# A change to a kernel

A Trainium2 kernel in raw Bass. Each change is traced through the code before it is run; then its result is given, and at the end why.

## The inputs

From the reference program:

~~~python
kernel_name = 'mk_seq_preln_d2_jaxref_r8_0fda52'
~~~

The reference program's inputs, by name, type and shape:

~~~text
L0_attn_x: float32 [2, 1024, 128]
L0_attn_norm_attn_w: float32 [128]
L0_attn_Wq: float32 [128, 128]
L0_attn_Wk: float32 [128, 32]
L0_attn_Wv: float32 [128, 32]
L0_attn_Wo: float32 [128, 128]
L0_attn_qn_w: float32 [8]
L0_attn_kn_w: float32 [8]
L0_attn_ssm_norm_w: float32 [128]
L0_attn_Wx: float32 [128, 320]
L0_attn_Wdt: float32 [64, 128]
L0_attn_bdt: float32 [128]
L0_attn_A_log: float32 [128, 128]
L0_attn_Dp: float32 [128]
L0_attn_Wsel: float32 [128, 128]
L0_attn_bsel: float32 [128]
L0_attn_sel_gate: float32 [128]
L0_attn_Wimp: float32 [128, 128]
L0_attn_bimp: float32 [128]
L0_attn_Wg: float32 [128, 128]
L0_attn_bg: float32 [128]
L0_attn_Wout: float32 [128, 128]
L0_attn_norm_ffn_w: float32 [128]
L0_attn_W1: float32 [128, 1024]
L0_attn_W2: float32 [512, 128]
L0_ffn_scores: float32 [512, 8]
L0_ffn_expert_weights: float32 [512, 2]
L0_ffn_expert_indices: int32 [512, 2]
L0_ffn_w1: float32 [8, 128, 512]
L0_ffn_w2: float32 [8, 512, 128]
L0_ffn_bias: float32 [128]
L1_attn_W_dq: float32 [32, 128]
L1_attn_W_uq: float32 [128, 32]
L1_attn_W_dkv: float32 [32, 128]
L1_attn_W_uk: float32 [128, 32]
L1_attn_W_uv: float32 [128, 32]
L1_attn_W_o: float32 [128, 128]
L1_ffn_w_r1: float32 [128, 32]
L1_ffn_b_r1: float32 [32]
L1_ffn_w_r2: float32 [32, 8]
L1_ffn_b_r2: float32 [8]
L1_ffn_w_h1: float32 [128, 32]
L1_ffn_b_h1: float32 [32]
L1_ffn_w_h2: float32 [32, 1]
L1_ffn_b_h2: float32 [1]
L1_ffn_expert_w1: float32 [8, 256, 64]
L1_ffn_expert_b1: float32 [8, 64]
L1_ffn_expert_w2: float32 [8, 64, 384]
L1_ffn_expert_b2: float32 [8, 384]
L1_ffn_w_s1: float32 [256, 64]
L1_ffn_b_s1: float32 [64]
L1_ffn_w_s2: float32 [64, 384]
L1_ffn_b_s2: float32 [384]
L1_ffn_shared_weight: float32 []
L1_ffn_w_f1: float32 [128, 256]
L1_ffn_b_f1: float32 [256]
L1_ffn_w_f2: float32 [256, 128]
L1_ffn_b_f2: float32 [128]
L1_ffn_integration_weight: float32 [128]
L1_ffn_mu: float32 [128]
~~~

## The kernel

This version passes the check below. Parts that the changes do not touch are left out, as marked.

~~~python
import numpy as np
import concourse.bass as bass
from concourse import mybir
from contextlib import ExitStack, contextmanager
F32 = mybir.dt.float32
BF16 = mybir.dt.bfloat16
I32 = mybir.dt.int32
ALU = mybir.AluOpType
ACT = mybir.ActivationFunctionType
AX = mybir.AxisListType
D = 128
BATCH, SEQ = 2, 1024
T = BATCH * SEQ
BLK = 512
NBLK = T // BLK
TILE = 128
NT = T // TILE
HEADS, KV, HD = 16, 4, 8
GROUPS = 4
N_STATE = 128
R_DT = 64
FF0 = 512
EXPERTS = 8
MOE_T = 512
EH = 64
BIG = 1.0e30
COLS = ["norm_attn_w", "ssm_norm_w", "bdt", "Dp", "bsel", "sel_gate", "bimp", "bg", "norm_ffn_w", "qn", "kn",
# ... lines 28 to 30 left out
MATS = {"ident": 128, "center": 128, "rot": 128, "mean128": 1, "stat_c": 32, "stat_q": 32, "stat_k": 32,
# ... lines 32 to 42 left out
class Core:
    def __init__(self, nc, ctx):
        self.nc, self.ctx = nc, ctx
        self.sem_ctx, self.sems, self.stale = ctx, [], []
        pairs = [ctx.enter_context(nc.psum_tensor(f"banks{2 * i}_{2 * i + 1}", [128, 2, BLK], F32)) for i in range(4)]
        self.pair = [p[:, :, :] for p in pairs]
# ... lines 49 to 51 left out
        self.cols = self.sb("cols", [128, len(COLS)])
        self.x = self.sb("x", [128, T])
        self.hn = self.sb("hn", [128, T])
    def sb(self, name, shape, dt=F32, ctx=None):
        return (ctx or self.ctx).enter_context(self.nc.sbuf_tensor(name, shape, dt))
    def sem(self, name):
        s = self.sem_ctx.enter_context(self.nc.semaphore(name))
        self.sems.append(s)
        return s
# ... lines 61 to 63 left out
        ctx = ExitStack()
# ... lines 65 to 73 left out
        for ctx, _ in self.stale:
# ... lines 75 to 80 left out
    def m(self, name, rows=128, lo=0, n=None):
        o = MOFF[name] + lo
        return self.mats[0:rows, o:o + (MATS[name] - lo if n is None else n)]
    def m_at(self, name, rows, cols=None):
        o = MOFF[name]
        cols = cols or slice(0, MATS[name])
# ... lines 87 to 92 left out
def linker(eng, sem):
    n = [0]
    def link(ins):
        n[0] += 1
        ins.then_inc(sem, 1)
# ... lines 98 to 101 left out
def sl(i, w=BLK):
    return slice(i * w, (i + 1) * w)
Q_ORDER = [0, 0, 0, 1, 1, 1, 2, 2, 2]
K_ORDER = [0, 1, 2] * 3
def attention(k, tag, q_lin, k_lin, k_heads, v, causal, attn_t, front, units, tok=None, residual=False,
# ... lines 107 to 113 left out
    KROWS = MROW + 3
    QT = SEQ // TILE
    UNITS = 2 * GROUPS
    CONSTS = 3 if causal else 1
    RING = 3
    with ExitStack() as ctx:
# ... lines 120 to 160 left out
        for place in range(2 * NE):
# ... lines 162 to 180 left out
        mparts_ready = [k.sem(f"{tag}_mparts_ready{h}") for h in range(2)]
# ... lines 182 to 189 left out
        normed = k.sem(f"{tag}_normed")
        own_dve = k.sem(f"{tag}_own_dve")
        own_norm = k.sem(f"{tag}_own_norm")
        final_turned = k.sem(f"{tag}_final_turned")
        final_copied = k.sem(f"{tag}_final_copied")
        vst = [k.sb(f"{tag}_vst{i}", [128, QT, nk, 32], F32, ctx) for i in range(2)]
        vst_cleared = k.sem(f"{tag}_vst_cleared")
# ... lines 197 to 202 stand in the diff
            eng.dma_start(ka[i % RING][HD * j:HD * j + HD, :, :], k_lin[K_ORDER[j], :, heads, sl(b, SEQ)])\
                .then_inc(loaded[i % 2], 16)
        with nc.Block() as block:
            @block.sync
            def _(sp):
                def load_part(i, p):
                    g, b = units[i]
                    if i == first_of[b]:
                        sp.wait_ge(front.sent[b][p], 32)
# ... lines 212 to 218 left out
                    for j in range(9):
                        if K_ORDER[j] == p:
                            load_k(sp, i, j)
                        if Q_ORDER[j] == p:
                            sp.dma_start(qa[i % RING][HD * j:HD * j + HD, :, :],
                                         q_lin[Q_ORDER[j], :, 4 * g:4 * g + 4, sl(b, SEQ)]).then_inc(loaded[i % 2], 16)
# ... lines 225 to 232 left out
                def mirror(i):
# ... lines 234 to 237 left out
                    sp.dma_start(ku[i % 2][64:128, :, :], ka[i % RING][0:64, :, BLK:SEQ]).then_inc(mirrored[i % 2], 16)
# ... lines 239 to 260 left out
            def _(pool):
# ... lines 262 to 264 left out
                nc.gpsimd.tensor_copy(ident_b[:, :], k.m("ident")).then_inc(const_ready, 1)
# ... lines 266 to 277 left out
            def _(pe):
                def kj(j):
                    return 0 if shared else j
                def max_unit(i, n):
# ... lines 282 to 286 left out
                    for lo in range(0, w, BLK):
# ... lines 288 to 293 left out
                        ins = nc.tensor.matmul(out[:, lo:hi], lhs, rhs, start=True, stop=not diag)
                        if diag:
                            ins = nc.tensor.matmul(out[:, w - TILE:w], ident_b[:, :], mask_qk[:, :], start=False,
                                                   stop=True)
                    ins.then_inc(max_scored, 1)
                def turn_max(i, half):
                    pe.wait_ge(mparts_ready[half], i + 1)
                    if i > 0:
                        pe.wait_ge(normed, 2 * i - 1 + half)
# ... lines 303 to 307 left out
                def exp_unit(i, s):
# ... lines 309 to 315 left out
                    for jj in range(2):
# ... lines 317 to 321 left out
                        ins = nc.tensor.matmul(out[:, c0:BLK], ka[i % RING][0:KROWS, kj(j), sl(kt, TILE)],
                                               qa[i % RING][0:KROWS, j, qb * BLK + c0:(qb + 1) * BLK], start=True,
                                               stop=not diag)
                        if diag:
                            ins = nc.tensor.matmul(out[:, c0:c0 + TILE], ident_b[:, :], mask_kq[:, :],
                                                   start=False, stop=True)
                        ins.then_inc(exp_scored, 1)
                def pv_quad(i, kt_slot, vstage, part):
# ... lines 330 to 337 left out
                    cols = slice(c0, mid) if part == 0 else slice(mid, BLK)
# ... lines 339 to 345 left out
                def turn_out(i, qb):
                    pe.wait_ge(osb_ready, 2 * i + qb + 1)
                    pe.wait_ge(normed, 2 * i + qb)
# ... lines 349 to 353 left out
                        last = nc.tensor.matmul(turned[:, sl(t, TILE)], osb[:, sl(t, TILE)], k.m("ident"),
                                                start=True, stop=True)
# ... lines 356 to 396 left out
                pe.wait_ge(normed, 16)
# ... lines 398 to 405 left out
            def _(act):
                def rows(i, half):
# ... lines 408 to 410 left out
                    nc.scalar.copy(mrow[:, half, :], turned[0:12, :]).then_inc(mrow_ready[half], 1)
                def out_copy(i, qb):
                    act.wait_ge(pv_done, NE * i + half_end[qb] + 1)
                    act.wait_ge(oturned, 2 * i + qb)
                    nc.scalar.copy(osb[:, :], out_acc[:, :]).then_inc(osb_ready, 1)
# ... lines 416 to 434 left out
                def stage(i):
# ... lines 436 to 440 left out
                    if i == first_of[b]:
                        front.v_wait(act, b)
                    heads = slice(g, g + 1) if shared else slice(4 * g, 4 * g + 4)
                    nc.scalar.copy(vst[i % 2][:, :, :, 0:HD], v[:, b * QT:(b + 1) * QT, heads, :]).then_inc(vstaged, 1)
# ... lines 445 to 452 left out
                for n in range(NBLK if not residual else 0):
                    act.wait_ge(final_turned, n + 1)
                    nc.scalar.copy(attn_t[:, sl(n)], k.bank[n % 2][:, :]).then_inc(final_copied, 1)
            @block.vector
            def _(dve):
                def link(ins, value, sem=own_dve):
                    ins.then_inc(sem, 1)
# ... lines 460 to 465 left out
                def combine(i, half):
# ... lines 467 to 476 left out
                    nc.vector.tensor_tensor(mp[:, :, 2, :], mr, mp[:, :, 1, :], ALU.subtract)\
                        .then_inc(mparts_ready[half], 1)
                    dve.wait_ge(mparts_ready[half], i + 1)
                def out_norm(i, qb):
                    dve.wait_ge(oturned, 2 * i + qb + 1)
                    dve.wait_ge(normed, 2 * i + qb)
# ... lines 483 to 486 left out
                    dst = attn_tok[:, t0:t0 + 4, sl(g, 32)].rearrange("p t (j c) -> p t j c", j=4)
                    nc.vector.tensor_tensor(dst, tv[:, :, :, 0:8],
                                            rden[:, :, :].unsqueeze(3).to_broadcast([128, 4, 4, 8]), ALU.mult)\
                        .then_inc(normed, 1)
# ... lines 491 to 516 left out
class HybridFront:
    Q_BANK = [0, 2, 1, 3]
    ROT_BANK = [1, 3, 6, 0]
    def __init__(self, k, d, ctx, scan, rall, sqc, v, attn_t):
        self.k, self.d = k, d
        self.scan, self.rall, self.sqc, self.v = scan, rall, sqc, v
# ... lines 523 to 527 left out
        self.wr = k.sb("wr", [128, 160], ctx=ctx)
        self.tq = scan.bt[:, :].rearrange("p (c t) -> p c t", c=2)
        self.tk = k.sb("rope_k", [128, 2, BLK], ctx=ctx)
        self.sqq = [scan.ct[:, sl(i)] for i in range(2)]
# ... lines 532 to 539 stand in the diff
        self.k_main, self.k_rest = (k.sb(f"front_work{i}", [128, BLK], ctx=ctx)[:, :] for i in range(2))
        self.tables_in = k.sem("front_tables_in")
        self.scaled = k.sem("front_scaled")
        self.fold_made = k.sem("front_fold_made")
# ... lines 544 to 571 left out
        self.kept = scan.kept
        self.scan_in = k.sem("front_scan_in")
        self.part_ready = [[k.sem(f"front_part_ready{h}{p}") for p in range(3)] for h in range(2)]
        self.sent = [[k.sem(f"front_sent{h}{p}") for p in range(3)] for h in range(2)]
    def send(self, sp, h, p):
        sp.wait_ge(self.part_ready[h][p], 2)
        sp.dma_start(self.d["q_lin"][p][:, sl(h, SEQ)], self.qparts[p][:, sl(h, SEQ)]).then_inc(self.sent[h][p], 16)
        sp.wait_ge(self.part_ready[h][p], 3)
        lin = self.d["k_lin"][p, 0:32, sl(h, SEQ)].rearrange("c (n t) -> n c t", n=2)
        sp.dma_start(lin, self.kparts[p][sl(h, 64), :]).then_inc(self.sent[h][p], 16)
# ... lines 582 to 589 left out
        load_part(0, 2)
    def sync_second(self, sp):
        for p in range(3):
            self.send(sp, 1, p)
# ... lines 594 to 605 stand in the diff
        nc, scan = self.k.nc, self.scan
        pool.wait_ge(self.part_ready[0][2], 3)
        pool.wait_ge(self.part_ready[1][2], 3)
        n = 0
# ... lines 610 to 615 stand in the diff
                        pool.wait_ge(kept, 16 * (n // 2))
                    x = scan.x_turned[:, 8 * b:8 * b + 8, channel:channel + 1].to_broadcast([128, 8, TILE])
                    nc.gpsimd.tensor_tensor(stage[:, :, :], scan.b_turned[:, 8 * b:8 * b + 8, :], x, ALU.mult)\
                        .then_inc(self.made_ahead, 1)
                    pool.wait_ge(self.made_ahead, n + 1)
                    pool.dma_start(self.d["ahead"][n], stage[:, :, :]).then_inc(kept, 16)
                    n += 1
        for i in range(2):
            pool.wait_ge(self.kept[i], 16 * (n // 2))
# ... lines 625 to 739 left out
    def scalar_first(self, act):
# ... lines 741 to 757 left out
        def highs(h):
            for i, b in enumerate((2 * h, 2 * h + 1)):
                act.wait_ge(self.unit_ready, 3 * h + i + 1)
                nc.scalar.copy(self.qparts[0][:, sl(b)], self.q_main[b]).then_inc(self.part_ready[h][0], 1)
            act.wait_ge(self.unit_ready, 3 * h + 3)
            rows = sl(h, 64)
            nc.scalar.copy(self.kparts[0][rows, :], self.k_main[rows, :]).then_inc(self.part_ready[h][0], 1)
        def middles(h, rest):
            for i, b in enumerate((2 * h, 2 * h + 1)):
                act.wait_ge(rest, i + 1)
                nc.scalar.copy(self.qparts[1][:, sl(b)], self.q_rest[b]).then_inc(self.part_ready[h][1], 1)
            act.wait_ge(rest, 3)
            rows = sl(h, 64)
            nc.scalar.copy(self.kparts[1][rows, :], self.k_rest[rows, :]).then_inc(self.part_ready[h][1], 1)
# ... lines 772 to 774 left out
        nc.scalar.copy(self.wkt[:, :], bank[4][0:32, 320:448]).then_inc(self.kturn_copied, 1)
# ... lines 776 to 781 left out
    def scalar_second(self, act):
# ... lines 783 to 785 left out
        nc.scalar.copy(self.rs_tok[:, :], k.bank[5][:, 0:NT]).then_inc(self.rs_copied, 1)
# ... lines 787 to 877 left out
    def vector_second(self, dve, n):
        k, nc = self.k, self.k.nc
        if n == 10:
            dve.wait_ge(self.v_made, 1)
            dve.wait_ge(self.rs_copied, 1)
            for j in range(4):
                nc.vector.tensor_tensor(self.v[:, :, :, :].rearrange("p (b j) g d -> p j b g d", j=4)[:, j],
                                        k.bank[6].rearrange("p (b j g d) -> p j b g d", b=NBLK, j=4, g=KV)[:, j],
                                        self.rs_tok[:, sl(j, 4)].unsqueeze(2).unsqueeze(3)
                                        .to_broadcast([128, NBLK, KV, HD]), ALU.mult)\
                .then_inc(self.v_taken, 1)
def by_head(lin):
    return lin.rearrange("p (h d) t -> p d h t", d=HD)
# ... lines 891 to 904 stand in the diff
        front = HybridFront(k, d, ctx, scan, rall, sqc, v, attn_t)
        attention(k, "attn0", by_head(d["q_lin"]), by_head(d["k_lin"][:, 0:32]), KV, v, False, attn_t, front,
                  [(g, b) for g in range(GROUPS) for b in range(2)], ssm_in, probs=sqc)
def prepare_scan(k, d, x_in, consts_in, rest_in, scan, hc, rall, sqc):
    with ExitStack() as ctx:
        prepare(k, d, ctx, x_in, consts_in, rest_in, scan, hc, rall, sqc)
# ... lines 911 to 917 stand in the diff
    sqc_ready = k.sem("prep_sqc")
    hc_ready = k.sem("prep_hc")
    stats_made = k.sem("prep_stats")
# ... lines 921 to 923 left out
    xn = k.sb("xn", [128, T], ctx=ctx)
    xg = k.sb("xg", [128, T], ctx=ctx)
    imp = k.sb("imp", [128, T], ctx=ctx)
    gate = k.sb("gate", [128, T], ctx=ctx)
# ... lines 928 to 934 stand in the diff
    bias_ready = k.sem("prep_bias")
    ones_set = k.sem("prep_ones")
    xn_ready = k.sem("prep_xn")
# ... lines 938 to 943 left out
    gate_ready = k.sem("prep_gate")
    bt_ready = k.sem("prep_bt")
    ct_ready = k.sem("prep_ct")
# ... lines 947 to 956 stand in the diff
    tables = k.sem("prep_tables")
    sent = k.sem("prep_sent")
    own_act = k.sem("prep_own_act")
    NB = NBLK
    order = [(what, b) for what in ("dr", "z", "sel") for b in range(NB)]
    for pair in ((0, 1), (2, 3)):
        order += [(what, b) for b in pair for what in ("B", "C")]
        order += [(what, b) for b in pair for what in ("imp", "g")]
        if pair[0] == 0:
            order += [("r1", b) for b in range(NB)]
    order += [("bturn", b) for b in range(NB)] + [("xturn", b) for b in range(NB)]
    place = {what: n for n, what in enumerate(order)}
# ... lines 969 to 972 left out
    with nc.Block() as block:
        @block.tensor
        def _(pe):
            def product(what, b):
# ... lines 977 to 981 left out
                if what == "dr":
                    pe.wait_ge(xn_ready, NB if b == 0 else b + 1)
                    ins = nc.tensor.matmul(out[0:R_DT, :], k.m("Wx", lo=0, n=R_DT), x, start=True, stop=True)
                elif what == "z":
                    pe.wait_ge(dr_ready, b + 1)
                    pe.wait_ge(ones_set, 1)
                    ins = nc.tensor.matmul(out[:, :], k.m("Wdt", R_DT + 1), dr[:, sl(b)], start=True, stop=True)
                elif what == "sel":
                    ins = nc.tensor.matmul(out[:, :], k.m("Wsel"), x, start=True, stop=True)
                elif what == "B":
                    ins = nc.tensor.matmul(out[:, :], k.m("Wx", lo=R_DT, n=N_STATE), x, start=True, stop=True)
                elif what == "C":
                    ins = nc.tensor.matmul(out[:, :], k.m("Wx", lo=R_DT + N_STATE, n=N_STATE), x, start=True, stop=True)
                elif what == "imp":
                    pe.wait_ge(xg_ready, b + 1)
                    ins = nc.tensor.matmul(out[:, :], k.m("Wimp"), xg[:, sl(b)], start=True, stop=True)
                elif what == "g":
                    ins = nc.tensor.matmul(out[:, :], k.m("Wg"), xg[:, sl(b)], start=True, stop=True)
                elif what == "r1":
                    rows = sl(b, 32)
                    ins = nc.tensor.matmul(out[:, :], k.m_at("spread_1", rows).to_broadcast([32, 128]), rall[rows, :],
                                           start=True, stop=True)
                else:
                    src = bt if what == "bturn" else gate
                    if what == "bturn":
                        pe.wait_ge(bt_ready, b + 1)
                    else:
                        pe.wait_ge(dtx_ready, b + 1)
                    for j in range(4):
                        ins = nc.tensor.transpose(out[:, sl(j, TILE)], src[:, sl(4 * b + j, TILE)], k.m("ident"))
                ins.then_inc(made, 1)
# ... lines 1013 to 1031 left out
        def _(act):
            link = linker(act, own_act)
            def ready(what, b):
                act.wait_ge(made, place[(what, b)] + 1)
                return bank_of(what, b)
# ... lines 1037 to 1044 left out
            nc.scalar.activation(a_neg, a_neg, ACT.Exp).then_inc(a_made, 1)
            for b in range(NB):
                out = ready("dr", b)
                nc.scalar.copy(dr[0:R_DT, sl(b)], out[0:R_DT, :]).then_inc(dr_ready, 1)
            for b in range(NB):
                out = ready("z", b)
                link(nc.scalar.activation(log1[:, sl(b)], out[:, :], ACT.Abs))
                link(nc.scalar.activation(log1[:, sl(b)], log1[:, sl(b)], ACT.Exp, scale=-1.0))
                nc.scalar.activation(log1[:, sl(b)], log1[:, sl(b)], ACT.Ln, bias=1.0).then_inc(logs_ready, 1)
            act.wait_ge(bias_ready, 1)
            for b in range(NB):
                out = ready("sel", b)
                nc.scalar.activation(xg[:, sl(b)], out[:, :], ACT.Sigmoid, bias=bsg[:, :], scale=k.c("sel_gate"))\
                    .then_inc(sel_ready, 1)
            for b in range(NB):
                out = ready("imp", b)
# ... lines 1061 to 1081 stand in the diff
                dve.wait_ge(made, place[(what, b)] + 1)
                return bank_of(what, b)
            link = linker(dve, own_dve)
            dve.wait_ge(consts_in, 32)
            nc.vector.tensor_tensor(bsg[:, :], k.c("bsel"), k.c("sel_gate"), ALU.mult).then_inc(bias_ready, 1)
            for b in range(NB):
                dve.wait_ge(sqc_ready, b + 1)
                nc.vector.tensor_copy(hc[:, sl(b)], k.bank[b][:, :]).then_inc(hc_ready, 1)
# ... lines 1090 to 1094 left out
            for b in range(NB):
                dve.wait_ge(spread, b + 1)
                dve.wait_ge(hc_ready, b + 1)
# ... lines 1098 to 1107 left out
            def gated(b):
                dve.wait_ge(imp_ready, b + 1)
                out = ready("B", b)
                nc.vector.tensor_tensor(bt[:, sl(b)], imp[:, sl(b)], out[:, :], ALU.mult).then_inc(bt_ready, 1)
                out = ready("C", b)
                nc.vector.tensor_tensor(ct[:, sl(b)], imp[:, sl(b)], out[:, :], ALU.mult).then_inc(ct_ready, 1)
            def input_of(b):
                dve.wait_ge(xs_ready, b + 1)
# ... lines 1116 to 1131 stand in the diff
                out = ready("r1", b)
                nc.vector.tensor_tensor(k.hn[:, sl(b)], hc[:, sl(b)], out[:, :], ALU.mult).then_inc(hn_ready, 1)
            input_of(0)
            input_of(1)
            gated(2)
# ... lines 1137 to 1146 stand in the diff
            pool.wait_ge(ones_set, 1)
            pool.wait_ge(consts_in, 32)
# ... lines 1149 to 1156 stand in the diff
                nc.gpsimd.tensor_tensor(gate[:, sl(b)], gate[:, sl(b)], xg[:, sl(b)], ALU.mult).then_inc(xs_ready, 1)
        @block.sync
        def _(sp):
# ... lines 1160 to 1186 stand in the diff
    dt = [k.sb(f"dt{i}", [128, SEQ], ctx=ctx) for i in range(4)]
    da = [k.sb(f"da{i}", [128, SEQ], ctx=ctx) for i in range(4)]
# ... lines 1189 to 1195 stand in the diff
    zeroed = k.sem("scan_zeroed")
# ... lines 1197 to 1209 stand in the diff
    y_taken = k.sem("scan_y_taken")
    AHEAD = 2
    UNITS = 16
    STEPS = D // UNITS
    y_bank = k.bank[0:2]
    def step_of(b, jj):
# ... lines 1216 to 1223 stand in the diff
    with nc.Block() as block:
        @block.sync
        def _(sp):
            def load(b, jj, n):
                row = dt_rows[bass.ds(32 * (n % 4) + 4 * jj + n // 4, 1), b * SEQ:(b + 1) * SEQ]
                u = UNITS * step_of(b, jj) + n
# ... lines 1230 to 1238 stand in the diff
                for n in range(UNITS):
                    load(b, 0, n)
                with sp.Fori(1, STEPS) as jj:
                    for n in range(UNITS):
                        load(b, jj, n)
        @block.tensor
        def _(pe):
            def fill(b, jj, n):
                s = step_of(b, jj)
                u = UNITS * s + n
                pair = k.pair[PAIR[n]]
                after(pe, state_ready, u + LAST_USE[n] + 1, u, -LAST_USE[n])
                if n in TURNED:
                    t = turned_index(b, jj, n)
                    buf = ut[TURNED.index(n) % 2]
                    for i in range(8):
                        pe.wait_ge(ut_ready, 8 * t + i + 1)
                        ins = nc.tensor.transpose(pair[:, i // 4, sl(i % 4, TILE)], buf[:, i, :], k.m("ident"))
# ... lines 1257 to 1279 stand in the diff
                                            skip_group_check=True)
                if h == 1:
                    last.then_inc(summed, 1)
            def open_sums():
                for h in range(2):
                    nc.tensor.matmul(y_bank[h][:, :], zero[:, :], zero[:, 0:1].to_broadcast([128, BLK]), start=True,
                                     stop=False, skip_group_check=True)
            def close_sums():
                for h in range(2):
                    last = nc.tensor.matmul(y_bank[h][:, :], zero[:, :], zero[:, 0:1].to_broadcast([128, BLK]),
                                            start=False, stop=True, skip_group_check=True)
                last.then_inc(y_done, 1)
            def step(b, jj, last):
                first = isinstance(jj, int) and jj == 0
                for n in range(UNITS):
                    if n % 2 == 1:
                        jp, h = n // 4 - 1, (n % 4) // 2
# ... lines 1297 to 1326 left out
        def _(act):
            nc.scalar.activation(k.warm[:, :], k.m("ident")[0:1, 0:1], ACT.Exp)
            def columns(b, jj):
# ... lines 1330 to 1333 left out
                nc.scalar.copy(a_now[:, :, :], src).then_inc(now_copied, 1)
                src = x_turned[:, 8 * b:8 * b + 8, :].rearrange("p t (g j) -> p t g j", g=4)
                nc.scalar.copy(x_now[:, :, :, :], src[:, :, :, bass.ds(4 * jj, 4)]).then_inc(now_copied, 1)
                act.wait_ge(now_copied, 2 * s + 2)
            def decay(b, jj, n):
                jp, g = n // 4, n % 4
# ... lines 1340 to 1342 left out
                act.wait_ge(dt_arrived[n % 4], 16 * (4 * s + jp + 1))
                nc.scalar.activation(da[n % 4][:, :], dt[n % 4][:, :], ACT.Exp, scale=a_now[:, g, jp:jp + 1])\
                    .then_inc(decay_ready, 1)
            def make_input(b, jj, n):
                jp, g = n // 4, n % 4
                t = turned_index(b, jj, n)
                after(act, ut_turned, t - 1, t, 2)
                for i in range(8):
                    nc.scalar.activation(ut[TURNED.index(n) % 2][:, i, :], b_turned[:, 8 * b + i, :], ACT.Copy,
                                         scale=x_now[:, i, g, jp:jp + 1]).then_inc(ut_ready, 1)
# ... lines 1353 to 1363 left out
        def _(dve):
            nc.vector.memset(zero[:, :], 0.0).then_inc(zeroed, 1)
            def unit(b, jj, n):
# ... lines 1367 to 1387 stand in the diff
                    cols = slice(b * SEQ + h * BLK, b * SEQ + (h + 1) * BLK)
                    last = nc.vector.scalar_tensor_tensor(ssm_in[:, cols], k.hn[:, cols], k.c("Dp"), y_bank[h][:, :],
                                                          ALU.mult, ALU.add)
                last.then_inc(y_taken, 1)
            for b in range(2):
                for n in range(UNITS):
# ... lines 1394 to 1401 left out
        def _(pool):
# ... lines 1403 to 1407 left out
            def unit(b, jj, n):
                s = step_of(b, jj)
                u = UNITS * s + n
                jp = n // 4
                if n % 4 == 0:
# ... lines 1413 to 1418 stand in the diff
            for b in range(2):
                for n in range(UNITS):
                    unit(b, 0, n)
                with pool.Fori(1, STEPS) as jj:
                    for n in range(UNITS):
                        unit(b, jj, n)
class MiddleFront:
# ... lines 1426 to 1429 left out
    def __init__(self, k, d, ctx, attn_t, ssm_in, v):
# ... lines 1431 to 1485 left out
        self.rest_ready = k.sem("mid_rest")
# ... lines 1487 to 1491 left out
        self.sent = [[k.sem(f"mid_sent{h}{p}") for p in range(3)] for h in range(2)]
# ... lines 1493 to 1499 left out
        self.rest = p[4:8]
# ... lines 1501 to 1510 left out
    def send(self, sp, h, p):
        sp.wait_ge(self.part_ready[h][p], 4)
        for which, lin in enumerate((self.d["q_lin"], self.d["k_lin"])):
            sp.dma_start(lin[p][:, sl(h, SEQ)], self.halves[h][which][p]).then_inc(self.sent[h][p], 16)
# ... lines 1515 to 1549 left out
    def before_ring(self, sp, slot):
        for p in range(3 if slot else 0):
            sp.wait_ge(self.sent[2 - slot][p], 32)
# ... lines 1553 to 1845 left out
    def vector_first(self, dve):
# ... lines 1847 to 1865 left out
        def token_weights():
# ... lines 1867 to 1877 left out
            wp, rest = self.wp, self.wrest
# ... lines 1879 to 1891 left out
        def add(i):
# ... lines 1893 to 1895 left out
            if b:
                ins = nc.vector.scalar_tensor_tensor(k.x[:, sl(b)], k.x[:, sl(b)], k.c("moe_bias"), bank[4 + i % 2][:, :],
                                                     ALU.add, ALU.add)
            else:
                ins = nc.vector.tensor_tensor(k.x[:, sl(b)], k.x[:, sl(b)], bank[4 + i % 2][:, :], ALU.add)
# ... lines 1901 to 1911 left out
        def normed(i, n, out, slot, sem):
# ... lines 1913 to 1915 left out
        self.keep, self.group_newton, self.normed = keep, group_newton, normed
# ... lines 1917 to 1990 left out
def latent_layer(k, d, attn_t, ssm_in):
    with ExitStack() as ctx:
        v = k.sb("v1", [128, NT, HEADS, HD], ctx=ctx)
        front = MiddleFront(k, d, ctx, attn_t, ssm_in, v)
# ... lines 1995 to 1997 left out
PICK_ROWS = 3 * EXPERTS + 3
# ... lines 1999 to 2001 left out
def refine(k, d, ctx, y):
# ... lines 2003 to 2022 left out
    sel = k.sb("route_sel", [PICK_ROWS, EXPERTS, EH], BF16, ctx)
# ... lines 2024 to 2034 left out
    gate = [k.retired(3 * BLK * i, 3 * BLK).rearrange("p (s f) -> p s f", f=BLK) for i in range(2)]
# ... lines 2036 to 2046 left out
    made = k.sem("control_made")
# ... lines 2048 to 2075 left out
    normed = k.sem("route_normed")
# ... lines 2077 to 2088 left out
    tables = k.sem("route_tables")
# ... lines 2090 to 2095 left out
    RING = WIDE + 2
# ... lines 2097 to 2109 left out
    def cols(u):
# ... lines 2111 to 2114 left out
    place = {g: n for n, g in enumerate(listed)}
# ... lines 2116 to 2128 left out
    with nc.Block() as block:
        @block.tensor
        def _(pe):
# ... lines 2132 to 2188 left out
            def ring(first, count):
                for n in range(first, first + count):
# ... lines 2191 to 2196 left out
                    ins = turn(out, b, r) if r < 2 else widen(out, b, r - 2)
                    ins.then_inc(ring_made, 1)
            def hidden(u, lo=0, hi=PAIRS + 1):
# ... lines 2200 to 2205 left out
                for p in range(lo, hi):
# ... lines 2207 to 2214 left out
                    ins = nc.tensor.matmul(out, lx, xi[:, cols(u)], start=True, stop=not second(u))
                    if second(u):
                        ins = nc.tensor.matmul(out, lv, v[:, cols(u)], start=False, stop=True)
# ... lines 2218 to 2433 left out
        def _(dve):
# ... lines 2435 to 2448 left out
            def choose():
                b_r2 = k.m("b_r2").unsqueeze(1).to_broadcast([128, 4, EXPERTS])
                for b in range(NBLK):
                    dve.wait_ge(logits_made, b + 1)
                    ins = nc.vector.tensor_tensor(lg[:, sl(b, 4), :], b_r2,
# ... lines 2454 to 2506 left out
            def read_beta(u):
# ... lines 2508 to 2516 left out
                nc.vector.tensor_scalar_sub(err[u % 2][:, :], xi[:, cols(u)], k.c("mu")).then_inc(err_ready, 1)
# ... lines 2518 to 2624 left out
        def _(pool):
            k.clear_stale(pool)
            def link(ins, value):
                ins.then_inc(tables, 1)
                pool.wait_ge(tables, value)
            link(nc.gpsimd.tensor_copy(ident_b[:, :], k.m("ident")), 1)
# ... lines 2631 to 2645 left out
            nc.gpsimd.tensor_tensor(b2w[:, :], b2_acc, b2, ALU.add).then_inc(tables, 1)
# ... lines 2647 to 2655 left out
def build_program(nc, d, y):
    with ExitStack() as ctx:
        k = Core(nc, ctx)
        scratch = {}
        for name, rows in (("q", HEADS), ("k", HEADS)):
            scratch[f"{name}_lin"] = nc.dram_tensor(f"{name}_lin", [3, rows * HD, T], BF16, kind="Internal").ap()
        scratch["dt_rows"] = nc.dram_tensor("dt_rows", [128, T], F32, kind="Internal").ap()
        d = {**d, **scratch}
# ... lines 2664 to 2672 stand in the diff
        ahead_kept = [k.sem(f"ahead_kept{i}") for i in range(2)]
        first = MOFF["eye96"]
        with nc.Block() as block:
            @block.scalar
            def _(act):
                act.dma_start(k.mats[:, 0:first], d["mats"][:, 0:first]).then_inc(consts_in, 16)
                act.dma_start(k.cols[:, :], d["cols"]).then_inc(consts_in, 16)
            @block.sync
            def _(sp):
                for h in range(2):
                    sp.dma_start(k.x[:, sl(h, SEQ)], d["x"][:, sl(h, SEQ)]).then_inc(x_in[h], 16)
                sp.dma_start(k.mats[:, first:], d["mats"][:, first:]).then_inc(rest_in, 16)
        with ExitStack() as layer:
            attn_t = k.sb("attn_t", [128, T], ctx=layer)
            ssm_in = k.sb("ssm_in", [128, T], ctx=layer)
            with ExitStack() as kept:
# ... lines 2689 to 2694 stand in the diff
                    with k.scope():
                        hybrid_attention(k, d, scan, rall, sqc, ssm_in, attn_t)
                with k.scope():
                    scan_whole(k, d, scan, ssm_in)
# ... lines 2699 to 2707 left out
def constants():
    i = np.arange(128)
    m = {"ident": np.eye(128), "center": np.eye(128) - 1.0 / D,
# ... lines 2711 to 2716 left out
         "eye96": i[:, None] % 32 == np.arange(32)[None], "iota8": np.tile(np.arange(8.0), (128, 1)),
# ... lines 2718 to 2733 left out
def lay_out(inp):
# ... lines 2735 to 2755 left out
    cols = np.zeros((128, len(COLS)), np.float32)
# ... lines 2757 to 2806 left out
~~~

## The check

Each version is built for the chip and then run in the instruction-level simulator with its race detector on. The run must end, and the outputs must be finite and agree with the reference within bounds. A version can fail by a data race, a semaphore race, a deadlock, NaN or inf, wrong values, a read of memory that it has not written, or a refusal by the build. The simulator fills memory that was never written with NaN and refuses most reads of bytes that still belong to an earlier tile.

## Change 1, to the kernel above

~~~diff
--- before.py
+++ after.py
@@ -197,6 +197,7 @@
         vstaged = k.sem(f"{tag}_vstaged")
         first_of = [min(i for i, u in enumerate(units) if u[1] == b) for b in range(2)]
         front.borrow(probs, qa, ka, ident_b, const_ready)
+        front.mparts_ready = mparts_ready
         def load_k(eng, i, j):
             g, b = units[i]
             heads = slice(g, g + 1) if shared else slice(4 * g, 4 * g + 4)
@@ -532,8 +533,9 @@
         self.sqk, self.y0 = scan.ct[:, sl(2)], scan.ct[:, sl(3)]
         self.ya = k.sb("norm_step", [128, BLK], ctx=ctx)
         self.rs_tok = k.sb("rs_tok", [128, NT], ctx=ctx)
-        self.qparts = [scan.xparts[:, i, :] for i in range(3)]
-        self.kparts = [scan.xparts[:, 3, sl(i)] for i in range(3)]
+        parts = k.sb("qk_parts", [128, 4, T], BF16, ctx)
+        self.qparts = [parts[:, i, :] for i in range(3)]
+        self.kparts = [parts[:, 3, sl(i)] for i in range(3)]
         self.stage = [k.sb(f"made_ahead{i}", [128, SEQ // TILE, TILE], ctx=ctx) for i in range(2)]
         self.q_main = [attn_t[:, sl(b)] for b in blocks(T)]
         self.q_rest = [self.stage[b // 2].rearrange("p t m -> p (t m)")[:, sl(b % 2)] for b in blocks(T)]
@@ -594,12 +596,7 @@
     def sync_third(self, sp):
         sp.wait_ge(self.unit_ready, 6)
         sp.dma_start(self.scan.ct[:, :], self.d["ct_kept"]).then_inc(self.scan_in, 16)
-        sp.dma_start(self.scan.bt[:, :], self.d["bt_kept"]).then_inc(self.scan_in, 16)
-        for p in range(3):
-            for g in range(4):
-                sp.dma_start(self.scan.xparts[32 * p:32 * p + 32, g, :], self.d["xparts_kept"][p, sl(g, 32), :])\
-                    .then_inc(self.scan_in, 16)
-        sp.wait_ge(self.scan_in, 16 * 14)
+        sp.wait_ge(self.scan_in, 16)
     def gpsimd_first(self, pool):
         self.k.clear_stale(pool)
     def gpsimd_third(self, pool):
@@ -610,6 +607,8 @@
         for b in range(2):
             for jj in range(D // 16):
                 for m in AHEAD_UNITS:
+                    if n >= 9 and n % 8 == 1:
+                        pool.wait_ge(self.mparts_ready[(n // 8 - 1) % 2], (n // 8 + 1) // 2)
                     channel = 32 * (m % 4) + 4 * jj + m // 4
                     stage, kept = self.stage[n % 2], self.kept[n % 2]
                     if n >= 2:
@@ -891,14 +890,11 @@
 class ScanInputs:
     def __init__(self, k, ctx, kept):
         self.kept = kept
-        self.bt = k.sb("bt", [128, T], ctx=ctx)
         self.ct = k.sb("ct", [128, T], ctx=ctx)
         self.b_turned = k.sb("b_turned", [128, NT, 128], ctx=ctx)
         self.x_turned = k.sb("x_turned", [128, NT, 128], ctx=ctx)
-        self.xparts = k.sb("xparts", [128, 4, T], BF16, ctx)
-        self.sel = k.sb("sel", [96, 32], BF16, ctx)
         self.a_neg = k.m("A_log")
-AHEAD_UNITS = [3, 5, 7, 11, 13, 15]
+AHEAD_UNITS = [2, 4, 6, 8, 10, 12, 14, 15]
 def hybrid_attention(k, d, scan, rall, sqc, ssm_in, attn_t):
     with ExitStack() as ctx:
         v = k.sb("v", [128, NT, KV, HD], ctx=ctx)
@@ -911,7 +907,7 @@
 def prepare(k, d, ctx, x_in, consts_in, rest_in, scan, hc, rall, sqc):
     nc = k.nc
     bt, ct, b_turned, x_turned = scan.bt, scan.ct, scan.b_turned, scan.x_turned
-    sel, a_neg = scan.sel, scan.a_neg
+    a_neg = scan.a_neg
     y0 = k.sb("prep_guess", [128, BLK], ctx=ctx)
     ya = k.sb("prep_step", [128, BLK], ctx=ctx)
     centred = k.sem("prep_centred")
@@ -928,7 +924,6 @@
     delta = k.sb("delta", [128, T], ctx=ctx)
     log1 = k.sb("log1", [128, T], ctx=ctx)
     dr = k.sb("dr", [R_DT + 1, T], ctx=ctx)
-    parts = [k.sb(f"xparts_lin{i}", [128, T], BF16, ctx) for i in range(3)]
     bsg = k.sb("bsg", [128, 1], ctx=ctx)
     made = k.sem("prep_made")
     spread = k.sem("prep_spread")
@@ -947,10 +942,6 @@
     hn_ready = k.sem("prep_hn")
     xs_ready = k.sem("prep_xs")
     dtx_ready = k.sem("prep_dtx")
-    high_ready = k.sem("prep_high")
-    rest_ready = k.sem("prep_rest")
-    middle_ready = k.sem("prep_middle")
-    low_ready = k.sem("prep_low")
     b_copied = k.sem("prep_b_copied")
     x_copied = k.sem("prep_x_copied")
     a_made = k.sem("prep_a")
@@ -1061,21 +1052,10 @@
                 nc.scalar.activation(imp[:, sl(b)], out[:, :], ACT.Sigmoid, bias=k.c("bimp")).then_inc(imp_ready, 1)
                 out = ready("g", b)
                 nc.scalar.activation(gate[:, sl(b)], out[:, :], ACT.Sigmoid, bias=k.c("bg")).then_inc(gate_ready, 1)
-            for b in range(NB):
-                act.wait_ge(dtx_ready, b + 1)
-                nc.scalar.copy(parts[0][:, sl(b)], gate[:, sl(b)]).then_inc(high_ready, 1)
-                if b == 0:
-                    continue
-                out = ready("bturn", b - 1)
-                nc.scalar.copy(b_turned[:, sl(b - 1, 4), :].rearrange("p t m -> p (t m)"), out[:, :])\
-                    .then_inc(b_copied, 1)
-            out = ready("bturn", NB - 1)
-            nc.scalar.copy(b_turned[:, sl(NB - 1, 4), :].rearrange("p t m -> p (t m)"), out[:, :]).then_inc(b_copied, 1)
-            for b in range(NB):
-                act.wait_ge(rest_ready, b + 1)
-                nc.scalar.copy(parts[1][:, sl(b)], log1[:, sl(b)]).then_inc(middle_ready, 1)
-                out = ready("xturn", b)
-                nc.scalar.copy(x_turned[:, sl(b, 4), :].rearrange("p t m -> p (t m)"), out[:, :]).then_inc(x_copied, 1)
+            for what, dst, copied in (("bturn", b_turned, b_copied), ("xturn", x_turned, x_copied)):
+                for b in range(NB):
+                    out = ready(what, b)
+                    nc.scalar.copy(dst[:, sl(b, 4), :].rearrange("p t m -> p (t m)"), out[:, :]).then_inc(copied, 1)
         @block.vector
         def _(dve):
             def ready(what, b):
@@ -1116,16 +1096,6 @@
                 dve.wait_ge(delta_ready, b + 1)
                 nc.vector.tensor_tensor(gate[:, sl(b)], gate[:, sl(b)], delta[:, sl(b)], ALU.mult)\
                     .then_inc(dtx_ready, 1)
-            def rest(b):
-                dve.wait_ge(high_ready, b + 1)
-                dve.wait_ge(dtx_ready, b + 1)
-                nc.vector.tensor_tensor(log1[:, sl(b)], gate[:, sl(b)], parts[0][:, sl(b)], ALU.subtract)\
-                    .then_inc(rest_ready, 1)
-            def low(b):
-                dve.wait_ge(middle_ready, b + 1)
-                dve.wait_ge(rest_ready, b + 1)
-                nc.vector.tensor_tensor(parts[2][:, sl(b)], log1[:, sl(b)], parts[1][:, sl(b)], ALU.subtract)\
-                    .then_inc(low_ready, 1)
             gated(0)
             gated(1)
             for b in range(NB):
@@ -1137,10 +1107,6 @@
             input_of(2)
             gated(3)
             input_of(3)
-            for b in range(NB):
-                rest(b)
-            for b in range(NB):
-                low(b)
         @block.gpsimd
         def _(pool):
             nc.gpsimd.memset(dr[R_DT:R_DT + 1, :], 1.0).then_inc(ones_set, 1)
@@ -1149,8 +1115,6 @@
             pool.wait_ge(a_made, 1)
             nc.gpsimd.tensor_scalar_mul(a_neg, a_neg, -1.0).then_inc(tables, 1)
             pool.wait_ge(tables, 1)
-            nc.gpsimd.tensor_copy(sel[:, :], k.m("eye96", 96)).then_inc(tables, 1)
-            pool.wait_ge(tables, 2)
             for b in range(NB):
                 pool.wait_ge(gate_ready, b + 1)
                 pool.wait_ge(xg_ready, b + 1)
@@ -1160,27 +1124,23 @@
             for h in range(2):
                 sp.wait_ge(delta_ready, 2 * h + 2)
                 sp.dma_start(d["dt_rows"][:, sl(h, SEQ)], delta[:, sl(h, SEQ)]).then_inc(sent, 16)
-            for ready, buf, kept in ((bt_ready, bt, "bt_kept"), (ct_ready, ct, "ct_kept")):
-                sp.wait_ge(ready, NB)
-                sp.dma_start(d[kept], buf[:, :]).then_inc(sent, 16)
-            for p, ready in enumerate((high_ready, middle_ready, low_ready)):
-                sp.wait_ge(ready, NB)
-                sp.dma_start(d["xparts_kept"][p], parts[p][:, :]).then_inc(sent, 16)
-            sp.wait_ge(sent, 16 * 7)
+            sp.wait_ge(ct_ready, NB)
+            sp.dma_start(d["ct_kept"], ct[:, :]).then_inc(sent, 16)
+            sp.wait_ge(sent, 16 * 3)
 def scan_whole(k, d, scan, ssm_in):
     with ExitStack() as ctx:
         scan_states(k, ctx, scan, d["dt_rows"], d["ahead"], ssm_in)
     k.free_stale()
 def scan_states(k, ctx, scan, dt_rows, ahead, ssm_in):
     nc = k.nc
-    bt, ct, b_turned, x_turned, xparts = scan.bt, scan.ct, scan.b_turned, scan.x_turned, scan.xparts
-    sel, a_neg = scan.sel, scan.a_neg
+    ct, b_turned, x_turned = scan.ct, scan.b_turned, scan.x_turned
+    a_neg = scan.a_neg
     free = k.m("Wx")
     one_band, x_now = free[:, 0:64], free[:, 64:192].rearrange("p (t g j) -> p t g j", g=4, j=4)
     a_now = free[:, 192:208].rearrange("p (g j) -> p g j", g=4)
     zero = k.m("Wdt")
-    SPREAD = [1, 9]
-    TURNED = [n for n in range(16) if n not in SPREAD + AHEAD_UNITS]
+    TURNED = [n for n in range(16) if n not in AHEAD_UNITS]
+    ON_DVE = 8
     NA = len(AHEAD_UNITS)
     PAIR = [1, 2, 3, 1, 2, 3, 1, 2, 3, 1, 2, 3, 1, 2, 3, 2]
     LAST_USE = [max(m for m in range(-16, n) if PAIR[m % 16] == PAIR[n]) - n for n in range(16)]
@@ -1189,7 +1149,7 @@
     st = [k.sb(f"st{i}", [128, SEQ], ctx=ctx) for i in range(4)]
     hc = [k.sb(f"hc{i}", [128, SEQ], ctx=ctx) for i in range(8)]
     ut = [k.sb(f"ut{i}", [128, 8, 128], ctx=ctx) for i in range(2)]
-    ua = [k.sb(f"ua{i}", [128, 8, 128], ctx=ctx) for i in range(3)]
+    ua = [k.sb(f"ua{i}", [128, 8, 128], ctx=ctx) for i in range(4)]
     col = [k.sb(f"onecol{i}", [128, 32], ctx=ctx) for i in range(2)]
     band_made = k.sem("scan_band_made")
     now_copied = k.sem("scan_now_copied")
@@ -1197,13 +1157,12 @@
     dt_arrived = [k.sem(f"scan_dt_arrived{i}") for i in range(4)]
     ut_ready = k.sem("scan_ut_ready")
     ut_turned = k.sem("scan_ut_turned")
-    ua_arrived = [k.sem(f"scan_ua_arrived{i}") for i in range(3)]
+    ua_arrived = [k.sem(f"scan_ua_arrived{i}") for i in range(4)]
     ua_turned = k.sem("scan_ua_turned")
-    dtx_spread = k.sem("scan_dtx_spread")
     decay_ready = k.sem("scan_decay_ready")
-    input_ready = k.sem("scan_input_ready")
     state_ready = k.sem("scan_state_ready")
     hc_ready = k.sem("scan_hc_ready")
+    hc_on_dve = k.sem("scan_hc_on_dve")
     summed = k.sem("scan_summed")
     col_ready = k.sem("scan_col_ready")
     y_done = k.sem("scan_y_done")
@@ -1216,8 +1175,8 @@
         return jj + STEPS * b if b else jj
     def turned_index(b, jj, n):
         return len(TURNED) * step_of(b, jj) + TURNED.index(n)
-    def spread_index(b, jj, n):
-        return len(SPREAD) * step_of(b, jj) + SPREAD.index(n)
+    def by_pool(s, n):
+        return (UNITS - 1) * s + n - (1 if n > ON_DVE else 0)
     def after(eng, sem, value, u, n):
         if not isinstance(u, int) or u >= n:
             eng.wait_ge(sem, value)
@@ -1230,9 +1189,9 @@
                 if n + 2 in AHEAD_UNITS:
                     q = AHEAD_UNITS.index(n + 2)
                     place = NA * step_of(b, jj) + q
-                    after(sp, ua_turned, place - 2, place, 3)
+                    after(sp, ua_turned, place - 3, place, 4)
                     source = ahead[bass.ds(NA * (jj + STEPS * b) + q, 1)].rearrange("n p t m -> (n p) t m")
-                    sp.dma_start(ua[q % 3][:, :, :], source).then_inc(ua_arrived[q % 3], 16)
+                    sp.dma_start(ua[q % 4][:, :, :], source).then_inc(ua_arrived[q % 4], 16)
                 after(sp, decay_ready, u - 3, u, 4)
                 sp.dma_start(dt[n % 4][:, :], row.to_broadcast([128, SEQ])).then_inc(dt_arrived[n % 4], 16)
             for b in range(2):
@@ -1257,23 +1216,18 @@
                         if i == 7:
                             ins.then_inc(ut_turned, 1)
                     return
-                if n in AHEAD_UNITS:
-                    q = AHEAD_UNITS.index(n)
-                    pe.wait_ge(ua_arrived[q % 3], 16 * (NA // 3 * s + q // 3 + 1))
-                    for i in range(8):
-                        ins = nc.tensor.transpose(pair[:, i // 4, sl(i % 4, TILE)], ua[q % 3][:, i, :], k.m("ident"))
-                    ins.then_inc(ua_turned, 1)
-                    return
-                w = sel[:, bass.ds(4 * jj + n // 4, 1)].to_broadcast([96, 128])
-                for h in range(2):
-                    cols = slice(b * SEQ + h * BLK, b * SEQ + (h + 1) * BLK)
-                    last = nc.tensor.matmul(pair[:, h, :], w, xparts[0:96, n % 4, cols], start=True, stop=True)
-                last.then_inc(dtx_spread, 1)
+                q = AHEAD_UNITS.index(n)
+                pe.wait_ge(ua_arrived[q % 4], 16 * (NA // 4 * s + q // 4 + 1))
+                for i in range(8):
+                    ins = nc.tensor.transpose(pair[:, i // 4, sl(i % 4, TILE)], ua[q % 4][:, i, :], k.m("ident"))
+                ins.then_inc(ua_turned, 1)
             def reduce(b, jj, jp, h):
                 s = step_of(b, jj)
                 if h == 0:
                     pe.wait_ge(col_ready, 4 * s + jp + 1)
-                    pe.wait_ge(hc_ready, UNITS * s + 4 * jp + 4)
+                    pe.wait_ge(hc_ready, by_pool(s, 4 * jp + 4))
+                    if jp == ON_DVE // 4:
+                        pe.wait_ge(hc_on_dve, s + 1)
                 for g in range(4):
                     last = nc.tensor.matmul(y_bank[h][32 * g:32 * g + 32, :], col[jp % 2][:, :],
                                             hc[(4 * jp + g) % 8][:, sl(h)], start=False, stop=False,
@@ -1367,21 +1321,22 @@
                 s = step_of(b, jj)
                 u = UNITS * s + n
                 pair = k.pair[PAIR[n]]
-                if n in SPREAD:
-                    made = spread_index(b, jj, n) + 1
-                    dve.wait_ge(dtx_spread, made)
-                    b_rows = bt[:, b * SEQ:(b + 1) * SEQ].rearrange("p (h t) -> p h t", h=2)
-                    nc.vector.tensor_tensor(pair[:, :, :], b_rows, pair[:, :, :], ALU.mult).then_inc(input_ready, 1)
-                    dve.wait_ge(input_ready, made)
-                elif n in AHEAD_UNITS:
+                if n in AHEAD_UNITS:
                     dve.wait_ge(ua_turned, NA * s + AHEAD_UNITS.index(n) + 1)
                 else:
                     dve.wait_ge(ut_turned, turned_index(b, jj, n) + 1)
                 dve.wait_ge(decay_ready, u + 1)
-                after(dve, hc_ready, u - 3, u, 4)
+                after(dve, hc_ready, by_pool(s, n - 3), u, 4)
+                if n == ON_DVE + 4:
+                    dve.wait_ge(hc_on_dve, s + 1)
                 nc.vector.tensor_tensor_scan(st[n % 4][:, :], da[n % 4][:, :],
                                              pair[:, :, :].rearrange("p h t -> p (h t)"), 0.0,
                                              ALU.mult, ALU.add).then_inc(state_ready, 1)
+                if n == ON_DVE:
+                    dve.wait_ge(state_ready, u + 1)
+                    dve.wait_ge(summed, 4 * s + n // 4 - 1)
+                    nc.vector.tensor_tensor(hc[n % 8][:, :], st[n % 4][:, :], ct[:, b * SEQ:(b + 1) * SEQ], ALU.mult)\
+                        .then_inc(hc_on_dve, 1)
             def take_sums(b):
                 dve.wait_ge(y_done, b + 1)
                 for h in range(2):
@@ -1413,6 +1368,8 @@
                     after(pool, summed, 4 * s + jp - 1, u, 8)
                     one_at_j = one_band[:, bass.ds(jj * -4 + (31 - jp), 32)]
                     nc.gpsimd.tensor_copy(col[jp % 2][:, :], one_at_j).then_inc(col_ready, 1)
+                if n == ON_DVE:
+                    return
                 pool.wait_ge(state_ready, u + 1)
                 nc.gpsimd.tensor_tensor(hc[n % 8][:, :], st[n % 4][:, :], ct[:, b * SEQ:(b + 1) * SEQ], ALU.mult)\
                     .then_inc(hc_ready, 1)
@@ -2664,9 +2621,7 @@
         x_in = [k.sem(f"x_arrived{h}") for h in range(2)]
         consts_in = k.sem("consts_arrived")
         rest_in = k.sem("weights_arrived")
-        for name in ("bt", "ct"):
-            scratch[f"{name}_kept"] = nc.dram_tensor(f"{name}_kept", [128, T], F32, kind="Internal").ap()
-        scratch["xparts_kept"] = nc.dram_tensor("xparts_kept", [3, 128, T], BF16, kind="Internal").ap()
+        scratch["ct_kept"] = nc.dram_tensor("ct_kept", [128, T], F32, kind="Internal").ap()
         scratch["ahead"] = nc.dram_tensor("ahead", [T // SEQ * D // 16 * len(AHEAD_UNITS), 128, SEQ // TILE, TILE], F32,
                                           kind="Internal").ap()
         d = {**d, **scratch}
@@ -2689,6 +2644,7 @@
                 scan = ScanInputs(k, kept, ahead_kept)
                 with ExitStack() as normed:
                     rall = k.sb("norms", [128, BLK], ctx=normed)
+                    scan.bt = k.sb("bt", [128, T], ctx=normed)
                     sqc = [k.sb(f"centred_squares{i}", [128, 2, BLK], ctx=normed) for i in range(2)]
                     with k.scope():
                         prepare_scan(k, d, x_in, consts_in, rest_in, scan, ssm_in, rall, sqc)
~~~

### Trace

1. The hunks, in order.
 - `attention`: hands `mparts_ready` to the front.
 - `HybridFront`: `qparts`/`kparts` move from `scan.xparts` to new `qk_parts`.
 - `sync_third`: reloads only `ct`; `scan_in` total is 16.
 - `gpsimd_third`: new waits on `mparts_ready`.
 - `ScanInputs`: loses `bt`, `xparts`, `sel`; `AHEAD_UNITS` grows from 6 to 8.
 - `prepare`: loses the three-part split, its four semaphores, the `sel` copy and four DMAs.
 - `scan_states`: no SPREAD units, 4 `ua` slots, unit 8's `hc` made on DVE, `by_pool` counts.
 - `build_program`: `bt_kept` and `xparts_kept` go; `scan.bt` lives in `normed`.

2. Does the pool throttle ask for values that come? n runs to 2*8*8 = 128, and waits fall at n = 9, 17, ..., 121. n=9: index (1-1)%2 = 0, value 1. n=17: index 1, value 1. n=25: index 0, value 2. n=121: 15, so index 0, value 8. `combine(i, half)` adds one per unit, i = 0..7, as its own `dve.wait_ge(mparts_ready[half], i + 1)` shows, so 8 is reached. The attribute is set before `nc.Block()`. Could attention need Pool later and close a cycle? `ident_b` is made with `const_ready` near the top of the Pool stream; the place of the `gpsimd_third` call and lines 266 to 277 are left out, so that part remains unseen. No printed cycle exists.

3. `stage` reuse: unit n waits `kept` at 16*(n//2). For n=2 that is 16 (DMA 0), for n=127 1008 (63 earlier DMAs on slot 1). The final wait is 16*64 for each slot. DRAM `ahead` has 2*128//16*8 = 128 entries. The scan reads `NA * (jj + STEPS * b) + q`, last 8*15+7 = 127, in the writer's order, and the channel formula equals the row formula `32 * (n % 4) + 4 * jj + n // 4`. Matched.

4. `qk_parts`: `[128, 4, T]` BF16 is 4*2048*2 = 16384 bytes per partition, exactly what `xparts` took, and `sel` frees a little more. `kparts` uses columns 0 to 1535 of row 3. Writers are the ACT copies (and the third part's maker) that raise `part_ready`; `send` waits 2 and then 3 before its DMAs. Nothing now overwrites these bytes during attention, so removing the reload removes a write-after-read obligation. `load_part` still waits `sent` for 32.

5. `bt` lifetime: `scan.bt = k.sb(...)` precedes `prepare_scan`, which unpacks it. `hybrid_attention` sits at the deeper indentation inside `normed`, so `tq = scan.bt[...]` is live. `scan_whole` is outside and no longer names `bt`. `ct` is restored after `unit_ready` 6, and `scan_in` has one DMA, hence 16. In `prepare`, `sent` has two `dt_rows` stores plus `ct_kept`: 48 = 16*3, and the `ct` store waits `ct_ready` at 4.

6. `prepare` on ACT: removed waits are `dtx_ready` and `rest_ready`. Does a copy lose its order? Each copy goes through `ready(what, b)`, waiting `made` at its place, and PE waits `bt_ready` or `dtx_ready` before transposing. The order bturn 0..3, xturn 0..3 equals PE's own order, so an in-order bank wait cannot be turned round. Counts of `b_copied` and `x_copied` stay 4. The removed `rest` was a writer of `log1`; no remaining printed code needs that value. On Pool, `tables` reaches 1 and is waited at 1.

7. `ua` ring. `load` hits n = 0,2,4,6,8,10,12,13 for q = 0..7. Place p waits `ua_turned` ≥ p-3, which says place p-4 is turned: place 4 waits 1, place 8 (step 1, q=0) waits 5, place 127 waits 124. Arrival: `16 * (2*s + q//4 + 1)`: s=0 q=0 16, q=4 32; s=1 q=0 48; s=15 q=7 512. One DMA is in flight per semaphore, since the next waits the transposes that followed the full count. Does the wait at n=13 (unit 15, place 7) stall on something later? It needs unit 8 turned, whose `dt` and `ua` loads are long issued. No cycle.

8. TURNED becomes 0,1,3,5,7,9,11,13: eight, so t%2 agrees with `TURNED.index(n) % 2` over steps. `make_input` waits `ut_turned` t-1, slot free after t-2's transpose. Units 0 and 1 are neighbours now. With two slots, input 3 (t=2) needs fill(0), and fill(0) needs the previous step's unit 12 state (PAIR 1). Fill(1) needs unit 15 (PAIR 2). Both are earlier. The ACT loop that calls `make_input` (lines 1353 to 1363) is left out, so its lead cannot be read.

9. `by_pool`. Pool raises `hc_ready` 15 times a step. PE: jp=0 waits 15s+4, jp=1 15s+8, jp=2 by_pool(s,12) = 15s+11, jp=3 15s+15. Units 0..11 without 8 are 11: exact. DVE reuse of `st[n % 4]` needs unit n-4: n=0 waits 15s-3, and the prior step through unit 12 gives 15(s-1)+12, equal. n=11 waits 15s+8, units 0..7. n=12 waits by_pool(s,9) = 15s+8, which does not cover unit 8; `if n == ON_DVE + 4: dve.wait_ge(hc_on_dve, s + 1)` covers it. n=13 waits 15s+9, covering unit 9.

10. The new DVE multiply reads `st[0]` behind the scan: the Trainium skill's VectorE page says its DRAIN does not make a same-engine read-after-write safe. `dve.wait_ge(state_ready, u + 1)` supplies the order. It writes `hc[0]`, last read by reduce jp=0 of this step. `summed` is 4s+1 after that reduce, and the wait is 4*s + 8//4 - 1 = 4s+1. Equal. All operands are SBUF F32 [128,1024], legal for DVE.

11. Can that `summed` wait deadlock? PE issues jp=0, h=1 at n=7. Even two fills ahead it has passed at most fill(9), whose bank pair was last used by unit 6. The reduce needs `hc_ready` 15s+4. DVE has already issued scans 0..8, and Pool needs their `state_ready` and, past the first step, `summed` 4s-1, which an earlier reduce on PE's queue gives. Progress holds.

12. PE reads `hc[0]` at jp=2 after `hc_on_dve` ≥ s+1; h=1 follows on the same queue. Next step, Pool's unit 0 writes `hc[0]` after `summed` 4(s+1)-1 = 4s+3, reduce jp=2 done, thus also ordered after the DVE write. At n=8 Pool still waits `summed` and makes `col` before returning, so `col_ready` keeps four a step. Last step s=15: `hc_ready` 240, `hc_on_dve` 16, each attained.

13. Space in the scan: +4 KiB for `ua`, -8 for `bt`, -16 for `xparts`. Its semaphores: `hc_on_dve` and one `ua_arrived` in, two out.

14. Weighing: the riskiest new access is DVE's write of `hc[0]` and its reuse of `st[0]`, closed by `dve.wait_ge(summed, 4 * s + n // 4 - 1)` and the `ON_DVE + 4` wait. What remains is unseen: the ACT loop's lead over the new TURNED list and Pool's order around `gpsimd_third`. No printed line fails, so a pass is the forecast.

Verdict before the run: it passes the check (chance of passing: 80 in 100).

### Result

The version passed the check. It also gave the right result on a Trainium2 chip.

## Why change 1 passed

A near version deadlocked:

~~~text
DeadlockException: Deadlock detected!
simulate(): machine quiescent with 49 timeline(s) still parked — deadlock:
  core 0 I-10292: parked on SemWait { wait: SyncWait { sync_type: semaphore, id: 224, ant_name: Some("scan_ua_turned"), wait_mode: sem_ge_imm, wait_value: Some(1), wait_reg: None }, receive_overhead_ns: 11 }
  core 0 I-10869: parked on SemWait { wait: SyncWait { sync_type: semaphore, id: 226, ant_name: Some("scan_state_ready"), wait_mode: sem_ge_imm, wait_value: Some(2), wait_reg: None }, receive_overhead_ns: 35 }
[cut]
~~~

From that version to this one:

~~~diff
--- before.py
+++ after.py
@@ -895,5 +895,5 @@
         self.x_turned = k.sb("x_turned", [128, NT, 128], ctx=ctx)
         self.a_neg = k.m("A_log")
-AHEAD_UNITS = [1, 3, 5, 7, 9, 11, 13, 15]
+AHEAD_UNITS = [2, 4, 6, 8, 10, 12, 14, 15]
 def hybrid_attention(k, d, scan, rall, sqc, ssm_in, attn_t):
     with ExitStack() as ctx:
~~~

The place most easily broken is the producer side of `ua`. `load` issues the transfer for unit `n + 2`, under `if n + 2 in AHEAD_UNITS`, with n from 0 to 15. Only units from 2 up can therefore be fetched, and there is no prologue. The line that keeps this right is `AHEAD_UNITS = [2, 4, 6, 8, 10, 12, 14, 15]`: all eight q are loaded, at n = 0, 2, 4, 6, 8, 10, 12, 13.

The near version lists unit 1, which would need n = -1, so q = 0 is never loaded. PE then waits for `ua_arrived[0]` to reach 16. The next DMA that would raise it is q = 4, and that one waits for `ua_turned` ≥ 1, which only the transposes of q = 0 can give. The message shows this `scan_ua_turned` wait for 1. SP's wait for place 4 and DVE's wait for unit 1 both ask for that value, and the message does not say which is parked. The `scan_state_ready` wait for 2 is likely Pool after unit 0, because unit 1 is never scanned. The rule comes from the code: every unit waited for needs an issued load. The near version on a chip: not run.

The trace in hindsight. Step 7 decided it: "`load` hits n = 0,2,4,6,8,10,12,13 for q = 0..7" lists a load for each of the eight units, which is exactly what the near version lacks. Steps 9, 10 and 12 close the split of `hc` between Pool and DVE, and the recounted values agree: 15s+8 at n=12, 4s+1 for `summed`, 240 and 16 at the end. Steps 2 and 8 left doubts on left-out lines: Pool's order around `gpsimd_third` and the ACT loop's lead over TURNED. The pass settles that neither deadlocks or races in the simulator, and the chip run gave the right result.

To carry over. When a list of units fed by a prefetching loop changes, check that each unit, above all the first, is reached by the loop's look-ahead (`n + 2` from n = 0) or by a prologue, and that its consumer's wait has an issued DMA.
